# A change to a kernel

A Trainium2 kernel in raw Bass. Each change is traced through the code before it is run; then its result is given, and at the end why.

## The inputs

From the reference program:

~~~python
kernel_name = 'mk_adaln_d1_jaxref_r8_a32c88'
~~~

The reference program's inputs, by name, type and shape:

~~~text
L0_attn_hidden_states: float32 [4, 512, 512]
L0_attn_Wq: float32 [4096, 512]
L0_attn_Wkr: float32 [512, 512]
L0_attn_Wdk: float32 [512, 512]
L0_attn_Wupk: float32 [512, 512]
L0_attn_Wupv: float32 [1024, 512]
L0_attn_Wo: float32 [512, 4096]
L0_ffn_router_weight: float32 [64, 512]
L0_ffn_router_bias: float32 [64]
L0_ffn_expert_bias: float32 [64, 512]
L0_c: float32 [4, 512]
L0_wmod: float32 [512, 3072]
~~~

## The kernel

This version passes the check below. Parts that the changes do not touch are left out, as marked.

~~~python
from contextlib import ExitStack
import numpy as np
import concourse.bass as bass
from concourse import mybir
F32 = mybir.dt.float32
F32R = mybir.dt.float32r
ALU = mybir.AluOpType
ACT = mybir.ActivationFunctionType
P = 128
BATCH, SEQ, HID = 4, 512, 512
HEADS, KV, HD = 32, 8, 128
GROUP = HEADS // KV
LOW = 64
ROPE_HALF = 32
EXPERTS = 64
CH = HID // P
QT = SEQ // P
TILES = BATCH * QT
STEPS = BATCH * GROUP
NOPE = HD - 2 * ROPE_HALF
KVC = NOPE + HD
CAUSAL = P * QT * (QT + 1) // 2
SCALE = 1.0 / float(np.sqrt(np.float32(HD)))
EPS = 1e-5
MASKED = -1e30
LOWEST = -3e38
CHUNKS = ["wo0", "wo1", "wo2", "wo3", "wk", "wq0", "wv", "wq1", "wq2", "wq3"]
CHUNK_STEP = {1: [0, 1], 2: [2], 3: [3], 10: [4, 5], 11: [6], 12: [7], 13: [8], 14: [9]}
HALVES = [(3, 2), (1, 0)]
FIRST_CHUNKS = CHUNKS[4:]
def q_offset(qt):
    return P * qt * (qt + 1) // 2
KEY_ORDER = [0, 1, 3, 2]
KEY_OFFSET = {0: 0, 1: 512, 3: 896, 2: 1024}
class Mark:
    def __init__(self, ctx, nc, name, per=1, stride=STEPS, start=0):
        self.sem, self.per, self.stride, self.start = ctx.enter_context(nc.semaphore(name)), per, stride, start
    def up(self, instruction):
        instruction.then_inc(self.sem, 1)
    def wait(self, engine, t, n=None):
        g, k = t
        n = self.per if n is None else n
        constant = self.start + self.per * k + n
        if isinstance(g, int):
            value = self.per * self.stride * g + constant
            if value > 0:
                engine.wait_ge(self.sem, value)
        else:
            assert constant > 0
            engine.wait_ge(self.sem, g * (self.per * self.stride) + constant)
class Count:
    def __init__(self, ctx, nc, name):
        self.sem, self.value = ctx.enter_context(nc.semaphore(name)), 0
    def up(self, instruction, by=1):
        instruction.then_inc(self.sem, by)
        self.value += by
        return self.value
    def wait(self, engine, value=None):
        engine.wait_ge(self.sem, self.value if value is None else value)
def build(nc, A, out):
    pe, act, dve, pool, sp = nc.tensor, nc.scalar, nc.vector, nc.gpsimd, nc.sync
    ctx = ExitStack()
    with ctx:
        def mark(name, per=1, stride=STEPS, start=0):
            return Mark(ctx, nc, name, per, stride, start)
        def count(name):
            return Count(ctx, nc, name)
        base = (nc.sbuf_base + 63) // 64 * 64
        class Region:
            def __init__(self, start):
                self.at = start
            def take(self, name, shape, dt=F32):
                t = nc.alloc_sbuf_tensor_at(name, shape, dt, offset=self.at)
                self.at += (4 * int(np.prod(shape[1:])) + 31) // 32 * 32
                return t
        whole = Region(base)
        ident = whole.take("ident", [P, P])
# ... lines 78 to 82 left out
        stage = [whole.take(f"stage{i}", [P, HID]) for i in range(2)]
        attention_only = whole.at
# ... lines 85 to 90 left out
        OT = [whole.take(f"OT_{p}", [P, GROUP, SEQ], F32R) for p in ("hi", "lo")]
        PT = [whole.take(f"PT_{p}", [P, CAUSAL], F32R) for p in ("hi", "lo")]
# ... lines 93 to 96 left out
        kv_raw = whole.take("kv_raw", [P, SEQ])
        wait_slot = whole.take("wait_slot", [P, QT])
        rot_c = whole.take("rot_c", [P, SEQ])
        rot_s = whole.take("rot_s", [P, SEQ])
        row_max, neg_max, row_sum, row_inv = (
            [whole.take(f"{n}{i}", [P, QT]) for i in range(2)] for n in ("row_max", "neg_max", "row_sum", "row_inv"))
        assert whole.at <= nc.sbuf_usable_end
        pro = Region(shared)
# ... lines 105 to 122 left out
        bank = {n: ctx.enter_context(nc.psum_tensor(f"bank_{n}", [P, 512], F32))
                for n in ("ta", "tb", "s3", "s2", "s1", "q", "pv", "x")}
        wc_d = nc.dram_tensor("wc_scratch", [KV, P, CH, KVC], F32).ap()
        mod_d = nc.dram_tensor("mod_scratch", [4, BATCH, HID], F32).ap()
# ... lines 127 to 135 left out
        dve_pro, dve_mod, dve_ln, dve_xn, dve_h = (count("dve_pro"), count("dve_mod"), count("dve_ln"),
                                                   count("dve_xn"), count("dve_h"))
# ... lines 138 to 140 left out
        def load_wmod(j):
            if j >= 2:
                pe_mod.wait(sp, j - 1)
            d_wmod[j % 2].up(sp.dma_start(wmod[j % 2][:], wmod_v[j]), 16)
        def load_wup(n):
            if n >= 2:
                pe_comb.wait(act, CH * (n - 1))
            d_wup[n % 2].up(act.dma_start(wup[n % 2][:], A["wup"][n]), 16)
# ... lines 149 to 160 left out
        n = dve_pro.up(dve.tensor_scalar(c_exp[:], c_exp[:], 1.0, None, ALU.add))
        dve_pro.wait(dve, n)
        n = dve_pro.up(dve.reciprocal(c_exp[:], c_exp[:]))
        dve_pro.wait(dve, n)
        silu_ready = dve_pro.up(dve.tensor_tensor(c_silu[:], c_in[:], c_exp[:], ALU.mult))
        dve_pro.up(dve.memset(power[:], -0.5))
# ... lines 167 to 281 left out
        pool_w = mark("pool_w", 1, len(CHUNKS))
        d_w = [ctx.enter_context(nc.semaphore(f"d_w{i}")) for i in range(2)]
        parts = [2 if c == "wk" else 1 for c in CHUNKS]
        FIRST = len(FIRST_CHUNKS)
        def chunk_event(i):
            return FIRST + i
# ... lines 288 to 292 left out
        def first_dma_value(i):
            return 16 * sum(parts[4 + j] for j in range(i % 2, i + 1, 2))
# ... lines 295 to 330 left out
        pe_qp = mark("pe_qp")
# ... lines 332 to 346 left out
        dve_s = mark("dve_s", 2)
        dve_nm = mark("dve_nm", 2)
        dve_ri = mark("dve_ri", 2)
        dve_r = mark("dve_r")
# ... lines 351 to 353 left out
        dve_y = mark("dve_y", QT, BATCH, start=1)
# ... lines 355 to 358 left out
        def passes(hi_lo_a, hi_lo_b):
            return [(hi_lo_a[0], hi_lo_b[1]), (hi_lo_a[1], hi_lo_b[0]), (hi_lo_a[0], hi_lo_b[0])]
        def unit_of(t):
            return t[0], t[1] // GROUP
        def before(t, n=1):
            return t[0], t[1] - n
        def q_proj(t):
            g, k = t
            b, h = (k // GROUP) % BATCH, k % GROUP
            dve_r.wait(pe, before(t))
            if b == 0:
                i = CHUNKS.index(f"wq{h}")
                shift = 0 if k < STEPS else 1
                pool_w.wait(pe, (g, len(CHUNKS) * (shift - 1) + chunk_event(i)), 1)
            for c in range(CH):
                for n, (w, x) in enumerate(passes(wq, hT)):
                    mm = pe.matmul(bank["q"][:], w[:, h, c, :], x[:, b * CH + c, :],
                                   start=(c == 0 and n == 0), stop=(c == CH - 1 and n == 2))
            pe_qp.up(mm)
        def q_rope(t, k_first=False):
            pe_qp.wait(dve, t)
            pool_q.wait(dve, before(t))
            if t[1] % GROUP == 1 or k_first:
                pool_ka.wait(dve, unit_of(t))
            dve.tensor_tensor(rot_c[:], bank["q"][:], cos_t[:], ALU.mult)
            dve.tensor_tensor(rot_s[0:64, :], bank["q"][64:128, :], sin_t[64:128, :], ALU.mult)
            dve_r.up(dve.tensor_tensor(rot_s[64:128, :], bank["q"][0:64, :], sin_t[0:64, :], ALU.mult))
            dve_r.wait(pool, t)
            pool_a.up(pool.tensor_tensor(rot_c[:], rot_c[:], rot_s[:], ALU.add))
# ... lines 388 to 404 left out
        def k_proj(u):
            dve_y.wait(pe, before(u, 2))
            pe_k.up(project(u, wk, "wk"))
        def v_proj(u):
            act_kn.wait(pe, u)
            pe_v.up(project(u, wv, "wv"))
# ... lines 411 to 415 left out
        def k_rope(u, last_q):
            ps = bank["x"]
            pe_k.wait(dve, u)
            pool_a.wait(dve, last_q)
            dve.tensor_tensor(kv_raw[:], ps[:], cos_t[:], ALU.mult)
            dve.tensor_tensor(rot_s[0:32, :], ps[64:96, :], sin_t[64:96, :], ALU.mult)
            dve_kr.up(dve.tensor_tensor(rot_s[64:96, :], ps[0:32, :], sin_t[0:32, :], ALU.mult))
            dve_kr.wait(pool, u)
            pool_ka.up(pool.tensor_tensor(kv_raw[:], kv_raw[:], rot_s[:], ALU.add))
        def k_nope(u):
            pool_ka.wait(act, u)
            act.activation(kv_raw[32:64, :], bank["x"][32:64, :], ACT.Copy)
            act_kn.up(act.activation(kv_raw[96:128, :], bank["x"][96:128, :], ACT.Copy))
# ... lines 429 to 434 left out
        def v_transpose(u):
            act_vraw.wait(pe, u)
            for j in range(QT):
                mm = pe.transpose(bank["x"][:, j * P:(j + 1) * P], kv_raw[:, j * P:(j + 1) * P], ident[:])
            pe_vt.up(mm)
        v_flat = [w[:].rearrange("p j d -> p (j d)") for w in v]
        def v_split_hi(u):
            pe_vt.wait(act, u)
            pe_pv.wait(act, (u[0], GROUP * u[1] - 1))
            act_v.up(act.activation(v_flat[0], bank["x"][:], ACT.Copy))
        def v_split_lo(u):
            act_v.wait(dve, u)
            dve_v.up(dve.tensor_tensor(v_flat[1], bank["x"][:], v_flat[0].bitcast(F32), ALU.subtract))
        score_bank = {3: bank["s3"][:, 0:512], 2: bank["s2"][:, 0:384], 1: bank["s1"][:, 0:256],
                      0: bank["s1"][:, 256:384]}
        QUERY_ORDER = [3, 2, 1, 0]
        def scores(t):
            pool_q.wait(pe, t)
            if t[1] % GROUP == 0:
                pool_k.wait(pe, unit_of(t))
            dve_s.wait(pe, before(t))
            for qt in QUERY_ORDER:
                for n, (q, k) in enumerate(passes(qT[t[1] % 2], kT)):
                    mm = pe.matmul(score_bank[qt], q[:, qt * P:(qt + 1) * P], k[:, 0:(qt + 1) * P],
                                   start=(n == 0), stop=(n == 2))
                pe_s.up(mm)
        def row(t, qt):
            return probs[t[1] % 2][:, q_offset(qt):q_offset(qt + 1)]
        def mask_and_max(t, half):
# ... lines 464 to 473 left out
            dve_nm.up(dve.tensor_scalar(neg_max[m][:, cols], row_max[m][:, cols], -SCALE, None, ALU.mult))
        def exponentials(t, half):
            m = t[1] % 2
            dve_nm.wait(act, t, half + 1)
            for qt in HALVES[half]:
                ins = act.activation(row(t, qt), row(t, qt), ACT.Exp, bias=neg_max[m][:, qt:qt + 1], scale=SCALE,
                                     accum_out=row_sum[m][:, qt:qt + 1])
            act_exp.up(ins)
        def invert_sums(t, half):
            m = t[1] % 2
            cols = slice(HALVES[half][1], HALVES[half][0] + 1)
            act_exp.wait(dve, t, half + 1)
            dve_ri.up(dve.reciprocal(row_inv[m][:, cols], row_sum[m][:, cols]))
        def normalise(t, half):
            dve_ri.wait(act, t, half + 1)
            for qt in HALVES[half]:
                ins = act.activation(row(t, qt), row(t, qt), ACT.Copy, scale=row_inv[t[1] % 2][:, qt:qt + 1])
            if half:
                act_norm.up(ins)
        T_PARTS = [("ta", [0]), ("tb", [1, 3]), ("ta", [2])]
        def transpose_part(t, n):
            name, keys = T_PARTS[n]
            start = KEY_OFFSET[keys[0]]
            if n == 0:
                act_norm.wait(pe, t)
                dve_t.wait(pe, before(t))
            if n == 2:
                dve_t.wait(pe, t, 1)
            for kb in keys:
                for qt in range(kb, QT):
                    o = KEY_OFFSET[kb] - start + (qt - kb) * P
                    mm = pe.transpose(bank[name][:, o:o + P], row(t, qt)[:, kb * P:(kb + 1) * P], ident[:])
            pe_t.up(mm)
# ... lines 507 to 510 left out
        def split_part(t, n):
            at, size = part_range(n)
            pe_t.wait(act, t, n + 1)
            act_t.up(act.activation(PT[0][:, at:at + size], bank[T_PARTS[n][0]][:, 0:size], ACT.Copy))
            act_t.wait(dve, t, n + 1)
            dve_t.up(dve.tensor_tensor(PT[1][:, at:at + size], bank[T_PARTS[n][0]][:, 0:size],
                                       PT[0][:, at:at + size].bitcast(F32), ALU.subtract))
        def values(t, first_unit=False):
            h = t[1] % GROUP
            dve_t.wait(pe, t)
            if h == 0:
                dve_v.wait(pe, unit_of(t))
                dve_y.wait(pe, before(unit_of(t)), 3)
            else:
                dve_o.wait(pe, before(t))
            for kb in KEY_ORDER:
                for n, (a, p) in enumerate(passes(v, PT)):
                    mm = pe.matmul(bank["pv"][:, kb * P:SEQ], a[:, kb, :],
                                   p[:, KEY_OFFSET[kb]:KEY_OFFSET[kb] + (QT - kb) * P],
                                   start=(kb == 0 and n == 0), stop=(kb == KEY_ORDER[-1] and n == 2))
            pe_pv.up(mm)
        def o_split_hi(t):
            pe_pv.wait(act, t)
            act_o.up(act.activation(OT[0][:, t[1] % GROUP, :], bank["pv"][:], ACT.Copy))
        def o_split_lo(t):
            h = t[1] % GROUP
            act_o.wait(dve, t)
            dve_o.up(dve.tensor_tensor(OT[1][:, h, :], bank["pv"][:], OT[0][:, h, :].bitcast(F32), ALU.subtract))
        def out_proj(u, last=False):
            dve_o.wait(pe, (u[0], GROUP * u[1] + GROUP - 1))
            if u[1] == 0:
                pool_w.wait(pe, (u[0], chunk_event(3)), 1)
            for j in range(QT):
                ps = bank["pv" if j % 2 == 0 else "x"]
                if j == 1 and not last:
                    dve_v.wait(pe, (u[0], u[1] + 1))
                if j >= 2:
                    dve_y.wait(pe, u, j - 1)
                for h in range(GROUP):
                    for n, (o, w) in enumerate(passes(OT, wo)):
                        mm = pe.matmul(ps[:], o[:, h, j * P:(j + 1) * P], w[:, h, :],
                                       start=(h == 0 and n == 0), stop=(h == GROUP - 1 and n == 2))
                pe_op.up(mm)
        def add_out(u):
            for j in range(QT):
                ps = bank["pv" if j % 2 == 0 else "x"]
                i = (u[1] % BATCH) * QT + j
                pe_op.wait(dve, u, j + 1)
                dve_y.up(dve.tensor_tensor(y[:, i, :], ps[:], y[:, i, :], ALU.add))
        def step(g, k, last=False, first=False):
            t, u = (g, k), (g, k // GROUP)
            h = k % GROUP
            has1, has3 = not last or k + 1 < STEPS, not last or k + 3 < STEPS
            more = not last or u[1] + 1 < BATCH
            nxt1, nxt3, prev, un = (g, k + 1), (g, k + 3), (g, k - 1), (g, u[1] + 1)
            nxt2 = (g, k + 2)
            has2 = not last or k + 2 < STEPS
            transpose_part(t, 0)
            transpose_part(t, 1)
            if has1:
                scores(nxt1)
            transpose_part(t, 2)
            if has3:
                q_proj(nxt3)
            if h == 0 and not first:
                out_proj(before(u))
            if more and h == 1:
                k_proj(un)
            if more and h == 2:
                v_proj(un)
            if more and h == 3:
                v_transpose(un)
            values(t)
            split_part(t, 0)
            split_part(t, 1)
            if not first:
                o_split_hi(prev)
            if h == 0:
                v_split_hi(u)
            if more and h == 2:
                k_nope(un)
            if more and h == 3:
                v_raw(un)
            if has2 and not first:
                q_split(nxt2)
            if more and h == 2:
                k_split(un)
            split_chunks(g, k, last)
            if has1:
                mask_and_max(nxt1, 0)
                exponentials(nxt1, 0)
                mask_and_max(nxt1, 1)
            split_part(t, 2)
            if not first:
                o_split_lo(prev)
            if h == 0:
                v_split_lo(u)
            if has1:
                exponentials(nxt1, 1)
                for half in (0, 1):
                    invert_sums(nxt1, half)
                    normalise(nxt1, half)
            if has3:
                q_rope(nxt3)
            if more and h == 1:
                k_rope(un, nxt3)
            if h == 0 and not first:
                add_out(before(u))
        def split_chunks(g, k, last):
            for i in CHUNK_STEP.get(k, []):
                name = CHUNKS[i]
                if last and i >= 4:
                    continue
                def free(name=name):
                    if name[:2] == "wo":
                        pe_pv.wait(act, (g, 0))
                    elif name == "wv":
                        pe_v.wait(act, (g, BATCH - 1))
                    elif name == "wk":
                        pe_k.wait(act, (g, BATCH - 1))
                    else:
                        pe_qp.wait(act, (g, STEPS - GROUP + int(name[2])))
                chunk_split(name, i % 2, dma_value(g, i), (g, chunk_event(i)), free)
        def group_loads(g, last=False):
            for i, name in enumerate(CHUNKS):
                if last and i >= 4:
                    break
                def stage_free(i=i):
                    pool_w.wait(sp, (g, chunk_event(i) - 2), 1)
                chunk_load(g if i < 4 else g + 1, name, i % 2, stage_free)
        ready = [layer_norm(0)]
# ... lines 642 to 655 left out
        for w in d_wc:
            w.wait(sp)
        for i, name in enumerate(FIRST_CHUNKS):
            def stage_free(i=i):
                if i >= 2:
                    pool_w.wait(sp, (0, i - 2), 1)
            chunk_load(0, name, i % 2, stage_free)
            chunk_split(name, i % 2, first_dma_value(i), (0, i), lambda: None)
# ... lines 664 to 671 left out
        dve_pro.wait(dve, rot_clear)
        d_const.wait(dve)
        dve_y.wait(dve, (0, -1))
        zero = (0, 0)
        k_proj(zero)
# ... lines 677 to 686 left out
        for half in (0, 1):
            mask_and_max(zero, half)
            exponentials(zero, half)
        for half in (0, 1):
# ... lines 691 to 702 left out
        for k in range(1, STEPS):
            step(KV - 1, k, last=True)
        final = (KV - 1, STEPS - 1)
        o_split_hi(final)
        o_split_lo(final)
        out_proj((KV - 1, BATCH - 1), last=True)
        add_out((KV - 1, BATCH - 1))
        ffn = Region(attention_only)
        gate1, shift2, scale2, gate2 = (
            [ffn.take(f"{n}{b}", [P, HID]) for b in range(BATCH)] for n in ("gate1_", "shift2_", "scale2_", "gate2_"))
        experts = ffn.take("experts", [EXPERTS, HID])
        router = ffn.take("router", [P, CH, EXPERTS])
        router_bias = ffn.take("router_bias", [P, EXPERTS])
        NB = 3
        x_in = [ffn.take(f"x_in{i}", [P, HID]) for i in range(NB)]
        h2 = [ffn.take(f"h2_{i}", [P, HID]) for i in range(NB)]
        h2T = [ffn.take(f"h2T_{i}", [P, CH, P]) for i in range(NB)]
        res = [ffn.take(f"res{i}", [P, HID]) for i in range(NB)]
        bn6 = [ffn.take(f"bn6_{i}", [P, 8]) for i in range(NB)]
        small = [ffn.take(f"small{i}", [P, 16]) for i in range(NB)]
        top8 = [ffn.take(f"top8_{i}", [P, 8]) for i in range(NB)]
        logit = [ffn.take(f"logit{i}", [P, EXPERTS]) for i in range(NB)]
        rest = [ffn.take(f"rest{i}", [P, EXPERTS]) for i in range(NB)]
        weight = [ffn.take(f"weight{i}", [P, EXPERTS]) for i in range(NB)]
        weightT = [ffn.take(f"weightT{i}", [EXPERTS, P]) for i in range(NB)]
        half = ffn.take("half", [P, 1])
        assert ffn.at <= nc.sbuf_usable_end
        d_ffn, d_xin, d_out = count("d_ffn"), [count(f"d_xin{i}") for i in range(NB)], [count(f"d_out{i}") for i in range(NB)]
        f = {n: count(f"f_{n}") for n in ("dve", "pool", "act", "pe")}
        dve_y.wait(sp, (KV - 1, BATCH - 1))
        pool_w.wait(sp, (KV - 1, chunk_event(3)), 1)
        for n, tiles in enumerate((gate1, shift2, scale2, gate2)):
            for b in range(BATCH):
                d_ffn.up(sp.dma_start(tiles[b][:], mod_d[n, b:b + 1, :].broadcast_to([P, HID])), 16)
        d_ffn.up(sp.dma_start(experts[:], A["eb"]), 16)
        d_ffn.up(sp.dma_start(router[:], A["rw"]), 16)
        d_ffn.up(sp.dma_start(router_bias[:], A["rb"].broadcast_to([P, EXPERTS])), 16)
        dve_y.wait(dve, (KV - 1, BATCH - 1))
        f["dve"].up(dve.memset(half[:], -0.5))
        for e in (dve, pool, pe, act):
            dve_y.wait(e, (KV - 1, BATCH - 1))
            d_ffn.wait(e)
        def self_wait(engine, name):
            f[name].wait(engine)
        x_rows = A["x"].rearrange("(i p) n -> i p n", p=P)
        out_rows = out.rearrange("(i p) n -> i p n", p=P)
        done = {}
        def load_x(i):
            if i >= NB:
                sp.wait_ge(f["dve"].sem, done[("x1", i - NB)])
            d_xin[i % NB].up(sp.dma_start(x_in[i % NB][:], x_rows[i]), 16)
        def ffn_norm(i):
            b, m = i // QT, i % NB
            load_x(i)
            yi, s = y[:, i, :], small[m]
            f["dve"].up(dve.tensor_tensor(yi, yi, gate1[b][:], ALU.mult))
            self_wait(dve, "dve")
            d_xin[m].wait(dve)
            done[("x1", i)] = f["dve"].up(dve.tensor_tensor(yi, yi, x_in[m][:], ALU.add))
            self_wait(dve, "dve")
            if i >= NB:
                dve.wait_ge(f["dve"].sem, done[("out", i - NB)])
            f["dve"].up(dve.bn_stats(bn6[m][:, 0:6], yi))
            self_wait(dve, "dve")
            f["dve"].up(dve.bn_aggr(s[:, 0:2], bn6[m][:, 0:6]))
            f["dve"].wait(pool)
            f["pool"].up(pool.tensor_scalar(s[:, 2:3], s[:, 1:2], EPS, None, ALU.add))
            self_wait(pool, "pool")
            f["pool"].up(pool.tensor_tensor(s[:, 3:4], s[:, 2:3], half[:], ALU.pow))
            f["pool"].wait(dve)
            if i >= NB:
                dve.wait_ge(f["pe"].sem, done[("h2T", i - NB)])
            f["dve"].up(dve.tensor_scalar(h2[m][:], yi, s[:, 0:1], s[:, 3:4], ALU.subtract, ALU.mult))
            f["dve"].wait(pool)
            f["pool"].up(pool.tensor_tensor(h2[m][:], h2[m][:], scale2[b][:], ALU.mult))
            self_wait(pool, "pool")
            done[("h2", i)] = f["pool"].up(pool.tensor_tensor(h2[m][:], h2[m][:], shift2[b][:], ALU.add))
        def ffn_router(i):
            m = i % NB
            ps, pl = bank["ta" if i % 2 == 0 else "tb"], bank["s3" if i % 2 == 0 else "s2"]
            pe.wait_ge(f["pool"].sem, done[("h2", i)])
            if i >= 2:
                pe.wait_ge(f["act"].sem, done[("h2T_copy", i - 2)])
                pe.wait_ge(f["dve"].sem, done[("logit", i - 2)])
            for c in range(CH):
                mm = pe.transpose(ps[:, c * P:(c + 1) * P], h2[m][:, c * P:(c + 1) * P], ident[:])
            done[("h2T", i)] = f["pe"].up(mm)
            f["pe"].wait(act)
            done[("h2T_copy", i)] = f["act"].up(act.activation(h2T[m][:].rearrange("p c t -> p (c t)"), ps[:], ACT.Copy))
            f["act"].wait(pe)
            for c in range(CH):
                mm = pe.matmul(pl[:, 0:EXPERTS], h2T[m][:, c, :], router[:, c, :], start=(c == 0), stop=(c == CH - 1))
            done[("logits_mm", i)] = f["pe"].up(mm)
            f["pe"].wait(dve)
            s = small[m]
            done[("logit", i)] = f["dve"].up(dve.tensor_tensor_reduce(
                logit[m][:], pl[:, 0:EXPERTS], router_bias[:], 1.0, LOWEST, ALU.add, ALU.max, s[:, 4:5]))
            self_wait(dve, "dve")
            f["dve"].up(dve.tensor_scalar(s[:, 5:6], s[:, 4:5], -1.0, None, ALU.mult))
            f["dve"].wait(act)
            f["act"].up(act.activation(logit[m][:], logit[m][:], ACT.Exp, bias=s[:, 5:6], accum_out=s[:, 6:7]))
            f["act"].wait(dve)
            f["dve"].up(dve.reciprocal(s[:, 7:8], s[:, 6:7]))
            f["dve"].up(dve.max(top8[m][:], logit[m][:]))
            self_wait(dve, "dve")
            f["dve"].up(dve.match_replace(rest[m][:], top8[m][:], logit[m][:], 0.0))
            self_wait(dve, "dve")
            f["dve"].up(dve.tensor_tensor(rest[m][:], logit[m][:], rest[m][:], ALU.subtract))
            self_wait(dve, "dve")
            if i >= NB:
                dve.wait_ge(f["pe"].sem, done[("mix", i - NB)])
            done[("weight", i)] = f["dve"].up(dve.tensor_scalar(
                weight[m][:], rest[m][:], s[:, 7:8], 0.0, ALU.mult, ALU.add, accum_out=s[:, 8:9]))
        def ffn_mix(i):
            b, m = i // QT, i % NB
            pw, px = bank["s1" if i % 2 == 0 else "q"], bank["pv" if i % 2 == 0 else "x"]
            pe.wait_ge(f["dve"].sem, done[("weight", i)])
            if i >= 2:
                pe.wait_ge(f["act"].sem, done[("wT", i - 2)])
                pe.wait_ge(f["dve"].sem, done[("mixed", i - 2)])
            f["pe"].up(pe.transpose(pw[0:EXPERTS, 0:P], weight[m][:], ident[:]))
            f["pe"].wait(act)
            done[("wT", i)] = f["act"].up(act.activation(weightT[m][:], pw[0:EXPERTS, 0:P], ACT.Copy))
            f["act"].wait(pe)
            done[("mix", i)] = f["pe"].up(pe.matmul(px[:], weightT[m][:], experts[:], start=True, stop=True))
            f["pe"].wait(dve)
            s = small[m]
            dve.wait_ge(f["pool"].sem, done[("h2", i)])
            if i >= NB:
                d_out[m].wait(dve)
            done[("mixed", i)] = f["dve"].up(dve.scalar_tensor_tensor(
                out=res[m][:], in0=h2[m][:], scalar=s[:, 8:9], in1=px[:], op0=ALU.mult, op1=ALU.add))
            f["dve"].wait(pool)
            f["pool"].up(pool.tensor_tensor(res[m][:], res[m][:], gate2[b][:], ALU.mult))
            f["pool"].wait(dve)
            done[("out", i)] = f["dve"].up(dve.tensor_tensor(res[m][:], res[m][:], y[:, i, :], ALU.add))
            f["dve"].wait(sp)
            d_out[m].up(sp.dma_start(out_rows[i], res[m][:]), 16)
        for i in range(TILES + 2):
            if i < TILES:
                ffn_norm(i)
            if 1 <= i <= TILES:
                ffn_router(i - 1)
            if i >= 2:
                ffn_mix(i - 2)
        for w in d_out:
            w.wait(sp)
def kernel(L0_attn_hidden_states, L0_attn_Wq, L0_attn_Wkr, L0_attn_Wdk, L0_attn_Wupk, L0_attn_Wupv, L0_attn_Wo,
           L0_ffn_router_weight, L0_ffn_router_bias, L0_ffn_expert_bias, L0_c, L0_wmod):
    import concourse.bacc as bacc
    from concourse.bass_utils import run_bass_kernel_spmd
    def lay(a, shape=None):
        a = np.ascontiguousarray(a)
        return a if shape is None else a.reshape(shape)
    upk = np.asarray(L0_attn_Wupk).reshape(KV, NOPE, HID)
    upv = np.asarray(L0_attn_Wupv).reshape(KV, HD, HID)
    up = np.concatenate([upk, upv], axis=1).reshape(KV // 2, 2 * KVC, CH, P).transpose(0, 3, 2, 1)
    inv_freq = 1.0 / 10000.0 ** (np.arange(0, HD, 2, dtype=np.float32) / HD)
    freqs = np.outer(np.arange(SEQ, dtype=np.float32), inv_freq)
    emb = np.concatenate([freqs, freqs], axis=-1)
    sign = np.concatenate([np.ones(HD // 2, np.float32), -np.ones(HD // 2, np.float32)])[:, None]
    causal = np.zeros((P, SEQ), np.float32)
    causal[:, SEQ - P:] = np.where(np.tril(np.ones((P, P), bool)), 0.0, MASKED)
    arrays = {
        "x": lay(L0_attn_hidden_states, (BATCH * SEQ, HID)),
        "c": lay(np.asarray(L0_c).T.reshape(CH, P, BATCH).transpose(1, 0, 2)),
        "wmod": lay(L0_wmod),
        "wq": lay(np.asarray(L0_attn_Wq).reshape(HEADS, HD, CH, P).transpose(0, 3, 2, 1), (HEADS * P, HID)),
        "wkr": lay(np.asarray(L0_attn_Wkr).reshape(KV, 2 * ROPE_HALF, CH, P).transpose(0, 3, 2, 1),
                   (KV * P, CH * 2 * ROPE_HALF)),
        "wdk": lay(L0_attn_Wdk),
        "wup": lay(up),
        "wo": lay(np.asarray(L0_attn_Wo).T),
        "rw": lay(np.asarray(L0_ffn_router_weight).T.reshape(CH, P, EXPERTS).transpose(1, 0, 2)),
        "rb": lay(L0_ffn_router_bias, (1, EXPERTS)),
        "eb": lay(L0_ffn_expert_bias),
        "cos": lay(np.cos(emb).astype(np.float32).T),
        "sin": lay(np.sin(emb).astype(np.float32).T * sign),
        "mask": causal,
        "ident": np.eye(P, dtype=np.float32),
    }
    nc = bacc.Bacc("TRN2", target_bir_lowering=False, num_devices=1)
    aps = {n: nc.dram_tensor(f"in_{n}", a.shape, F32, kind="ExternalInput").ap() for n, a in arrays.items()}
    out = nc.dram_tensor("out_y", (BATCH * SEQ, HID), F32, kind="ExternalOutput").ap()
    build(nc, aps, out)
    r = run_bass_kernel_spmd(nc, [{f"in_{n}": a for n, a in arrays.items()}], core_ids=[0])
    return r.results[0]["out_y"].reshape(BATCH, SEQ, HID)
~~~

## The check

Each version is built for the chip and then run in the instruction-level simulator with its race detector on. The run must end, and the outputs must be finite and agree with the reference within bounds. A version can fail by a data race, a semaphore race, a deadlock, NaN or inf, wrong values, a read of memory that it has not written, or a refusal by the build. The simulator fills memory that was never written with NaN and refuses most reads of bytes that still belong to an earlier tile. The race detector takes semaphore waits and drains, with what follows from them, as order. Queue order serves between TensorE's matmuls and transposes, except in the row-tile case below; on another engine it does not order a compute instruction's write after an earlier compute instruction's read, whatever the distance. It also counts as data races, when nothing orders them, two engines on one PSUM bank and 32-partition quadrant, reads included; two matmuls from different row tiles of one tiling mode into one bank and quadrant; and two Pool instructions in which different Q7 cores both read or both write the same 16 partitions, the cores being counted from each operand's start partition. A wait on an engine's compute instruction covers its earlier compute instructions. Most reads of SBUF or PSUM bytes last written under another tensor's name are refused, padding included.

## Change 1, to the kernel above

~~~diff
--- before.py
+++ after.py
@@ -65,6 +65,7 @@
             return Mark(ctx, nc, name, per, stride, start)
         def count(name):
             return Count(ctx, nc, name)
+        F_RING, W_RING = 5, 4
         base = (nc.sbuf_base + 63) // 64 * 64
         class Region:
             def __init__(self, start):
@@ -81,7 +82,8 @@
         y = whole.take("y", [P, TILES, HID])
         modT = whole.take("modT", [P, 2, CH, BATCH])
         stage = [whole.take(f"stage{i}", [P, HID]) for i in range(2)]
-        attention_only = whole.at
+        hi_start = whole.at
+        lo_start = hi_start + 4 * BATCH * CH * SEQ
         hT = [whole.take(f"hT_{p}", [P, BATCH * CH, SEQ], F32R) for p in ("hi", "lo")]
         wq = [whole.take(f"wq_{p}", [P, GROUP, CH, HD], F32R) for p in ("hi", "lo")]
         wk = [whole.take(f"wk_{p}", [P, CH, HD], F32R) for p in ("hi", "lo")]
@@ -100,7 +102,29 @@
         rot_s = whole.take("rot_s", [P, SEQ])
         row_max, neg_max, row_sum, row_inv = (
             [whole.take(f"{n}{i}", [P, QT]) for i in range(2)] for n in ("row_max", "neg_max", "row_sum", "row_inv"))
+        router_bias = whole.take("router_bias", [P, EXPERTS])
+        small = [whole.take(f"small{i}", [P, 9]) for i in range(F_RING)]
+        top8 = [whole.take(f"top8_{i}", [P, 8]) for i in range(F_RING)]
+        bn6 = [whole.take(f"bn6_{i}", [P, 6]) for i in range(F_RING)]
+        minus_half = whole.take("minus_half", [P, 1])
+        h2_last = whole.take("h2_last", [P, HID])
         assert whole.at <= nc.sbuf_usable_end
+        hT_bytes = 4 * CH * SEQ
+        after0 = Region(lo_start)
+        experts = after0.take("experts", [EXPERTS, HID])
+        router = after0.take("router", [P, CH, EXPERTS])
+        logit, rest, weight = ([after0.take(f"{n}{i}", [P, EXPERTS]) for i in range(W_RING)]
+                               for n in ("logit", "rest", "weight"))
+        weightT = [after0.take(f"weightT{i}", [EXPERTS, P]) for i in range(W_RING)]
+        assert after0.at <= lo_start + hT_bytes
+        after1 = Region(lo_start + hT_bytes)
+        h2 = [after1.take(f"h2_{i}", [P, HID]) for i in range(F_RING - 1)] + [h2_last]
+        gate1, shift2, scale2, gate2 = [], [], [], []
+        for b in range(BATCH):
+            under = Region(hi_start + b * hT_bytes)
+            for tiles, n in ((gate1, "gate1"), (shift2, "shift2"), (scale2, "scale2"), (gate2, "gate2")):
+                tiles.append(under.take(f"{n}_{b}", [P, HID]))
+        x_in, h2T = stage[0], stage[1]
         pro = Region(shared)
         c_in = pro.take("c_in", [P, CH, BATCH])
         c_exp = pro.take("c_exp", [P, CH, BATCH])
@@ -536,11 +560,11 @@
             h = t[1] % GROUP
             act_o.wait(dve, t)
             dve_o.up(dve.tensor_tensor(OT[1][:, h, :], bank["pv"][:], OT[0][:, h, :].bitcast(F32), ALU.subtract))
-        def out_proj(u, last=False):
+        def out_proj(u, last=False, tiles=range(QT)):
             dve_o.wait(pe, (u[0], GROUP * u[1] + GROUP - 1))
             if u[1] == 0:
                 pool_w.wait(pe, (u[0], chunk_event(3)), 1)
-            for j in range(QT):
+            for j in tiles:
                 ps = bank["pv" if j % 2 == 0 else "x"]
                 if j == 1 and not last:
                     dve_v.wait(pe, (u[0], u[1] + 1))
@@ -551,12 +575,167 @@
                         mm = pe.matmul(ps[:], o[:, h, j * P:(j + 1) * P], w[:, h, :],
                                        start=(h == 0 and n == 0), stop=(h == GROUP - 1 and n == 2))
                 pe_op.up(mm)
-        def add_out(u):
-            for j in range(QT):
+        def add_out(u, tiles=range(QT)):
+            for j in tiles:
                 ps = bank["pv" if j % 2 == 0 else "x"]
                 i = (u[1] % BATCH) * QT + j
                 pe_op.wait(dve, u, j + 1)
                 dve_y.up(dve.tensor_tensor(y[:, i, :], ps[:], y[:, i, :], ALU.add))
+        final = (KV - 1, STEPS - 1)
+        class Tiles:
+            def __init__(self, name):
+                self.sem = ctx.enter_context(nc.semaphore(name))
+            def up(self, instruction):
+                instruction.then_inc(self.sem, 1)
+            def wait(self, engine, i):
+                if i >= 0:
+                    engine.wait_ge(self.sem, min(i, TILES - 1) + 1)
+        (gated, x1, stat, aggregated, with_eps, root, normed, scaled, shifted, transposed, h2T_copy, logits_done,
+         bias, minus_max, exp_done, top_done, replaced, chosen, weighed, wT, wT_copy, mix_done, mixed, gated2,
+         out_done) = (Tiles(f"f_{n}") for n in (
+             "gated", "x1", "stat", "aggregated", "with_eps", "root", "normed", "scaled", "shifted", "transposed",
+             "h2T", "logits", "bias", "minus_max", "exp", "top", "replaced", "chosen", "weighed", "wT", "wT_copy",
+             "mix", "mixed", "gated2", "out"))
+        d_xin, d_router = count("d_xin"), count("d_router")
+        d_rows = [count(f"d_rows{b}") for b in range(BATCH)]
+        d_out = [count(f"d_out{i}") for i in range(F_RING)]
+        x_rows = A["x"].rearrange("(i p) n -> i p n", p=P)
+        out_rows = out.rearrange("(i p) n -> i p n", p=P)
+        def real(stage):
+            def run(i, *args):
+                if 0 <= i < TILES:
+                    stage(i, *args)
+            return run
+        @real
+        def ffn_load(i):
+            b = i // QT
+            if i == 0:
+                pool_w.wait(sp, (KV - 1, chunk_event(3)), 1)
+                pe_qp.wait(sp, (KV - 1, GROUP - 1))
+                d_router.up(sp.dma_start(experts[:], A["eb"]), 16)
+                d_router.up(sp.dma_start(router[:], A["rw"]), 16)
+                d_router.up(sp.dma_start(router_bias[:], A["rb"].broadcast_to([P, EXPERTS])), 16)
+            x1.wait(sp, i - 1)
+            d_xin.up(sp.dma_start(x_in[:], x_rows[i]), 16)
+            if i % QT == 0:
+                load_rows(b + 1)
+        def load_rows(b):
+            if b < BATCH:
+                pe_qp.wait(sp, (KV - 1, GROUP * b + GROUP - 1))
+                for n, tiles in enumerate((gate1, shift2, scale2, gate2)):
+                    d_rows[b].up(sp.dma_start(tiles[b][:], mod_d[n, b:b + 1, :].broadcast_to([P, HID])), 16)
+        @real
+        def ffn_gate(i):
+            b, j = i // QT, i % QT
+            d_rows[b].wait(pool, 64)
+            dve_y.wait(pool, (KV - 1, b), j + 1)
+            gated.up(pool.tensor_tensor(y[:, i, :], y[:, i, :], gate1[b][:], ALU.mult))
+        @real
+        def ffn_x1(i):
+            gated.wait(dve, i)
+            d_xin.wait(dve, 16 * (i + 1))
+            x1.up(dve.tensor_tensor(y[:, i, :], y[:, i, :], x_in[:], ALU.add))
+        @real
+        def ffn_stats(i):
+            m = i % F_RING
+            x1.wait(dve, i)
+            mixed.wait(dve, i - F_RING)
+            stat.up(dve.bn_stats(bn6[m][:], y[:, i, :]))
+            stat.wait(dve, i)
+            aggregated.up(dve.bn_aggr(small[m][:, 0:2], bn6[m][:]))
+            aggregated.wait(pool, i)
+            with_eps.up(pool.tensor_scalar(small[m][:, 2:3], small[m][:, 1:2], EPS, None, ALU.add))
+            with_eps.wait(pool, i)
+            root.up(pool.tensor_tensor(small[m][:, 3:4], small[m][:, 2:3], minus_half[:], ALU.pow))
+        @real
+        def ffn_norm(i):
+            b, m = i // QT, i % F_RING
+            root.wait(dve, i)
+            if i == 0:
+                pe_qp.wait(dve, (KV - 1, 2 * GROUP - 1))
+            if i >= F_RING:
+                d_out[m].wait(dve, 16 * (i // F_RING))
+            normed.up(dve.tensor_scalar(h2[m][:], y[:, i, :], small[m][:, 0:1], small[m][:, 3:4],
+                                        ALU.subtract, ALU.mult))
+            normed.wait(pool, i)
+            scaled.up(pool.tensor_tensor(h2[m][:], h2[m][:], scale2[b][:], ALU.mult))
+            scaled.wait(pool, i)
+            shifted.up(pool.tensor_tensor(h2[m][:], h2[m][:], shift2[b][:], ALU.add))
+        @real
+        def ffn_transpose(i, ps):
+            shifted.wait(pe, i)
+            for c in range(CH):
+                mm = pe.transpose(bank[ps][:, c * P:(c + 1) * P], h2[i % F_RING][:, c * P:(c + 1) * P], ident[:])
+            transposed.up(mm)
+        @real
+        def ffn_h2T(i, ps):
+            transposed.wait(act, i)
+            logits_done.wait(act, i - 1)
+            h2T_copy.up(act.activation(h2T[:], bank[ps][:], ACT.Copy))
+        @real
+        def ffn_logits(i, ps):
+            h2T_copy.wait(pe, i)
+            d_router.wait(pe, 48)
+            for c in range(CH):
+                mm = pe.matmul(bank[ps][:, 0:EXPERTS], h2T[:, c * P:(c + 1) * P], router[:, c, :],
+                               start=(c == 0), stop=(c == CH - 1))
+            logits_done.up(mm)
+        @real
+        def ffn_bias(i, ps):
+            s, w = small[i % F_RING], i % W_RING
+            logits_done.wait(dve, i)
+            chosen.wait(dve, i - W_RING)
+            d_router.wait(dve, 48)
+            bias.up(dve.tensor_tensor_reduce(logit[w][:], bank[ps][:, 0:EXPERTS], router_bias[:], 1.0, LOWEST,
+                                             ALU.add, ALU.max, s[:, 4:5]))
+            bias.wait(dve, i)
+            minus_max.up(dve.tensor_scalar(s[:, 5:6], s[:, 4:5], -1.0, None, ALU.mult))
+        @real
+        def ffn_exp(i):
+            s, w = small[i % F_RING], i % W_RING
+            minus_max.wait(act, i)
+            exp_done.up(act.activation(logit[w][:], logit[w][:], ACT.Exp, bias=s[:, 5:6], accum_out=s[:, 6:7]))
+        @real
+        def ffn_top(i):
+            s, w, t8 = small[i % F_RING], i % W_RING, top8[i % F_RING]
+            exp_done.wait(dve, i)
+            weighed.wait(dve, i - W_RING)
+            dve.reciprocal(s[:, 7:8], s[:, 6:7])
+            top_done.up(dve.max(t8[:], logit[w][:]))
+            top_done.wait(dve, i)
+            replaced.up(dve.match_replace(rest[w][:], t8[:], logit[w][:], 0.0))
+            replaced.wait(dve, i)
+            chosen.up(dve.tensor_tensor(rest[w][:], logit[w][:], rest[w][:], ALU.subtract))
+            chosen.wait(dve, i)
+            wT.wait(dve, i - W_RING)
+            weighed.up(dve.tensor_scalar(weight[w][:], rest[w][:], s[:, 7:8], 0.0, ALU.mult, ALU.add,
+                                         accum_out=s[:, 8:9]))
+        @real
+        def ffn_weights_T(i, ps):
+            weighed.wait(pe, i)
+            wT.up(pe.transpose(bank[ps][0:EXPERTS, 0:P], weight[i % W_RING][:], ident[:]))
+        @real
+        def ffn_weights_copy(i, ps):
+            wT.wait(act, i)
+            mix_done.wait(act, i - W_RING)
+            wT_copy.up(act.activation(weightT[i % W_RING][:], bank[ps][0:EXPERTS, 0:P], ACT.Copy))
+        @real
+        def ffn_mix(i, ps):
+            wT_copy.wait(pe, i)
+            mix_done.up(pe.matmul(bank[ps][:], weightT[i % W_RING][:], experts[:], start=True, stop=True))
+        @real
+        def ffn_out(i, ps):
+            b, m = i // QT, i % F_RING
+            mix_done.wait(dve, i)
+            shifted.wait(dve, i)
+            mixed.up(dve.scalar_tensor_tensor(out=h2[m][:], in0=h2[m][:], scalar=small[m][:, 8:9],
+                                              in1=bank[ps][:], op0=ALU.mult, op1=ALU.add))
+            mixed.wait(pool, i)
+            gated2.up(pool.tensor_tensor(h2[m][:], h2[m][:], gate2[b][:], ALU.mult))
+            gated2.wait(pool, i)
+            out_done.up(pool.tensor_tensor(h2[m][:], h2[m][:], y[:, i, :], ALU.add))
+            out_done.wait(act, i)
+            d_out[m].up(act.dma_start(out_rows[i], h2[m][:]), 16)
         def step(g, k, last=False, first=False):
             t, u = (g, k), (g, k // GROUP)
             h = k % GROUP
@@ -565,12 +744,19 @@
             nxt1, nxt3, prev, un = (g, k + 1), (g, k + 3), (g, k - 1), (g, u[1] + 1)
             nxt2 = (g, k + 2)
             has2 = not last or k + 2 < STEPS
+            n = k - GROUP - 1 if last and k > GROUP else None
             transpose_part(t, 0)
             transpose_part(t, 1)
             if has1:
+                if n is not None:
+                    bias.wait(pe, n - 3)
+                    wT_copy.wait(pe, n - 4)
+                    mixed.wait(pe, n - 5)
                 scores(nxt1)
             transpose_part(t, 2)
             if has3:
+                if n is not None:
+                    h2T_copy.wait(pe, n - 2)
                 q_proj(nxt3)
             if h == 0 and not first:
                 out_proj(before(u))
@@ -580,9 +766,21 @@
                 v_proj(un)
             if more and h == 3:
                 v_transpose(un)
+            if n is not None:
+                dve_s.wait(pe, nxt1 if has1 else t)
+                ffn_logits(n - 2, "s2")
+                ffn_weights_T(n - 3, "s1")
+                ffn_mix(n - 4, "s3")
             values(t)
+            if n is not None:
+                dve_r.wait(pe, nxt3 if has3 else final)
+                h2T_copy.wait(pe, n - 2)
+                ffn_transpose(n - 1, "q")
             split_part(t, 0)
             split_part(t, 1)
+            if n is not None:
+                ffn_exp(n - 3)
+                ffn_h2T(n - 2, "q")
             if not first:
                 o_split_hi(prev)
             if h == 0:
@@ -605,6 +803,9 @@
                 o_split_lo(prev)
             if h == 0:
                 v_split_lo(u)
+            if n is not None:
+                ffn_top(n - 3)
+                ffn_norm(n - 1)
             if has1:
                 exponentials(nxt1, 1)
                 for half in (0, 1):
@@ -616,6 +817,16 @@
                 k_rope(un, nxt3)
             if h == 0 and not first:
                 add_out(before(u))
+            if n is not None:
+                ffn_bias(n - 2, "s2")
+                ffn_weights_copy(n - 3, "s1")
+                ffn_out(n - 4, "s3")
+            if n is not None:
+                ffn_x1(n)
+                ffn_stats(n)
+            if last and k >= GROUP:
+                ffn_gate(k - GROUP)
+                ffn_load(k - GROUP)
         def split_chunks(g, k, last):
             for i in CHUNK_STEP.get(k, []):
                 name = CHUNKS[i]
@@ -669,7 +880,9 @@
             for w in d_mod + d_wc:
                 w.wait(e)
         rot_clear = dve_pro.up(dve.memset(rot_s[:], 0.0))
+        half_ready = dve_pro.up(dve.memset(minus_half[:], -0.5))
         dve_pro.wait(dve, rot_clear)
+        dve_pro.wait(pool, half_ready)
         d_const.wait(dve)
         dve_y.wait(dve, (0, -1))
         zero = (0, 0)
@@ -700,151 +913,36 @@
             for k in range(1, STEPS + 1):
                 step(g, k)
         group_loads(KV - 1, last=True)
+        load_rows(0)
         for k in range(1, STEPS):
             step(KV - 1, k, last=True)
-        final = (KV - 1, STEPS - 1)
         o_split_hi(final)
         o_split_lo(final)
-        out_proj((KV - 1, BATCH - 1), last=True)
-        add_out((KV - 1, BATCH - 1))
-        ffn = Region(attention_only)
-        gate1, shift2, scale2, gate2 = (
-            [ffn.take(f"{n}{b}", [P, HID]) for b in range(BATCH)] for n in ("gate1_", "shift2_", "scale2_", "gate2_"))
-        experts = ffn.take("experts", [EXPERTS, HID])
-        router = ffn.take("router", [P, CH, EXPERTS])
-        router_bias = ffn.take("router_bias", [P, EXPERTS])
-        NB = 3
-        x_in = [ffn.take(f"x_in{i}", [P, HID]) for i in range(NB)]
-        h2 = [ffn.take(f"h2_{i}", [P, HID]) for i in range(NB)]
-        h2T = [ffn.take(f"h2T_{i}", [P, CH, P]) for i in range(NB)]
-        res = [ffn.take(f"res{i}", [P, HID]) for i in range(NB)]
-        bn6 = [ffn.take(f"bn6_{i}", [P, 8]) for i in range(NB)]
-        small = [ffn.take(f"small{i}", [P, 16]) for i in range(NB)]
-        top8 = [ffn.take(f"top8_{i}", [P, 8]) for i in range(NB)]
-        logit = [ffn.take(f"logit{i}", [P, EXPERTS]) for i in range(NB)]
-        rest = [ffn.take(f"rest{i}", [P, EXPERTS]) for i in range(NB)]
-        weight = [ffn.take(f"weight{i}", [P, EXPERTS]) for i in range(NB)]
-        weightT = [ffn.take(f"weightT{i}", [EXPERTS, P]) for i in range(NB)]
-        half = ffn.take("half", [P, 1])
-        assert ffn.at <= nc.sbuf_usable_end
-        d_ffn, d_xin, d_out = count("d_ffn"), [count(f"d_xin{i}") for i in range(NB)], [count(f"d_out{i}") for i in range(NB)]
-        f = {n: count(f"f_{n}") for n in ("dve", "pool", "act", "pe")}
-        dve_y.wait(sp, (KV - 1, BATCH - 1))
-        pool_w.wait(sp, (KV - 1, chunk_event(3)), 1)
-        for n, tiles in enumerate((gate1, shift2, scale2, gate2)):
-            for b in range(BATCH):
-                d_ffn.up(sp.dma_start(tiles[b][:], mod_d[n, b:b + 1, :].broadcast_to([P, HID])), 16)
-        d_ffn.up(sp.dma_start(experts[:], A["eb"]), 16)
-        d_ffn.up(sp.dma_start(router[:], A["rw"]), 16)
-        d_ffn.up(sp.dma_start(router_bias[:], A["rb"].broadcast_to([P, EXPERTS])), 16)
-        dve_y.wait(dve, (KV - 1, BATCH - 1))
-        f["dve"].up(dve.memset(half[:], -0.5))
-        for e in (dve, pool, pe, act):
-            dve_y.wait(e, (KV - 1, BATCH - 1))
-            d_ffn.wait(e)
-        def self_wait(engine, name):
-            f[name].wait(engine)
-        x_rows = A["x"].rearrange("(i p) n -> i p n", p=P)
-        out_rows = out.rearrange("(i p) n -> i p n", p=P)
-        done = {}
-        def load_x(i):
-            if i >= NB:
-                sp.wait_ge(f["dve"].sem, done[("x1", i - NB)])
-            d_xin[i % NB].up(sp.dma_start(x_in[i % NB][:], x_rows[i]), 16)
-        def ffn_norm(i):
-            b, m = i // QT, i % NB
-            load_x(i)
-            yi, s = y[:, i, :], small[m]
-            f["dve"].up(dve.tensor_tensor(yi, yi, gate1[b][:], ALU.mult))
-            self_wait(dve, "dve")
-            d_xin[m].wait(dve)
-            done[("x1", i)] = f["dve"].up(dve.tensor_tensor(yi, yi, x_in[m][:], ALU.add))
-            self_wait(dve, "dve")
-            if i >= NB:
-                dve.wait_ge(f["dve"].sem, done[("out", i - NB)])
-            f["dve"].up(dve.bn_stats(bn6[m][:, 0:6], yi))
-            self_wait(dve, "dve")
-            f["dve"].up(dve.bn_aggr(s[:, 0:2], bn6[m][:, 0:6]))
-            f["dve"].wait(pool)
-            f["pool"].up(pool.tensor_scalar(s[:, 2:3], s[:, 1:2], EPS, None, ALU.add))
-            self_wait(pool, "pool")
-            f["pool"].up(pool.tensor_tensor(s[:, 3:4], s[:, 2:3], half[:], ALU.pow))
-            f["pool"].wait(dve)
-            if i >= NB:
-                dve.wait_ge(f["pe"].sem, done[("h2T", i - NB)])
-            f["dve"].up(dve.tensor_scalar(h2[m][:], yi, s[:, 0:1], s[:, 3:4], ALU.subtract, ALU.mult))
-            f["dve"].wait(pool)
-            f["pool"].up(pool.tensor_tensor(h2[m][:], h2[m][:], scale2[b][:], ALU.mult))
-            self_wait(pool, "pool")
-            done[("h2", i)] = f["pool"].up(pool.tensor_tensor(h2[m][:], h2[m][:], shift2[b][:], ALU.add))
-        def ffn_router(i):
-            m = i % NB
-            ps, pl = bank["ta" if i % 2 == 0 else "tb"], bank["s3" if i % 2 == 0 else "s2"]
-            pe.wait_ge(f["pool"].sem, done[("h2", i)])
-            if i >= 2:
-                pe.wait_ge(f["act"].sem, done[("h2T_copy", i - 2)])
-                pe.wait_ge(f["dve"].sem, done[("logit", i - 2)])
-            for c in range(CH):
-                mm = pe.transpose(ps[:, c * P:(c + 1) * P], h2[m][:, c * P:(c + 1) * P], ident[:])
-            done[("h2T", i)] = f["pe"].up(mm)
-            f["pe"].wait(act)
-            done[("h2T_copy", i)] = f["act"].up(act.activation(h2T[m][:].rearrange("p c t -> p (c t)"), ps[:], ACT.Copy))
-            f["act"].wait(pe)
-            for c in range(CH):
-                mm = pe.matmul(pl[:, 0:EXPERTS], h2T[m][:, c, :], router[:, c, :], start=(c == 0), stop=(c == CH - 1))
-            done[("logits_mm", i)] = f["pe"].up(mm)
-            f["pe"].wait(dve)
-            s = small[m]
-            done[("logit", i)] = f["dve"].up(dve.tensor_tensor_reduce(
-                logit[m][:], pl[:, 0:EXPERTS], router_bias[:], 1.0, LOWEST, ALU.add, ALU.max, s[:, 4:5]))
-            self_wait(dve, "dve")
-            f["dve"].up(dve.tensor_scalar(s[:, 5:6], s[:, 4:5], -1.0, None, ALU.mult))
-            f["dve"].wait(act)
-            f["act"].up(act.activation(logit[m][:], logit[m][:], ACT.Exp, bias=s[:, 5:6], accum_out=s[:, 6:7]))
-            f["act"].wait(dve)
-            f["dve"].up(dve.reciprocal(s[:, 7:8], s[:, 6:7]))
-            f["dve"].up(dve.max(top8[m][:], logit[m][:]))
-            self_wait(dve, "dve")
-            f["dve"].up(dve.match_replace(rest[m][:], top8[m][:], logit[m][:], 0.0))
-            self_wait(dve, "dve")
-            f["dve"].up(dve.tensor_tensor(rest[m][:], logit[m][:], rest[m][:], ALU.subtract))
-            self_wait(dve, "dve")
-            if i >= NB:
-                dve.wait_ge(f["pe"].sem, done[("mix", i - NB)])
-            done[("weight", i)] = f["dve"].up(dve.tensor_scalar(
-                weight[m][:], rest[m][:], s[:, 7:8], 0.0, ALU.mult, ALU.add, accum_out=s[:, 8:9]))
-        def ffn_mix(i):
-            b, m = i // QT, i % NB
-            pw, px = bank["s1" if i % 2 == 0 else "q"], bank["pv" if i % 2 == 0 else "x"]
-            pe.wait_ge(f["dve"].sem, done[("weight", i)])
-            if i >= 2:
-                pe.wait_ge(f["act"].sem, done[("wT", i - 2)])
-                pe.wait_ge(f["dve"].sem, done[("mixed", i - 2)])
-            f["pe"].up(pe.transpose(pw[0:EXPERTS, 0:P], weight[m][:], ident[:]))
-            f["pe"].wait(act)
-            done[("wT", i)] = f["act"].up(act.activation(weightT[m][:], pw[0:EXPERTS, 0:P], ACT.Copy))
-            f["act"].wait(pe)
-            done[("mix", i)] = f["pe"].up(pe.matmul(px[:], weightT[m][:], experts[:], start=True, stop=True))
-            f["pe"].wait(dve)
-            s = small[m]
-            dve.wait_ge(f["pool"].sem, done[("h2", i)])
-            if i >= NB:
-                d_out[m].wait(dve)
-            done[("mixed", i)] = f["dve"].up(dve.scalar_tensor_tensor(
-                out=res[m][:], in0=h2[m][:], scalar=s[:, 8:9], in1=px[:], op0=ALU.mult, op1=ALU.add))
-            f["dve"].wait(pool)
-            f["pool"].up(pool.tensor_tensor(res[m][:], res[m][:], gate2[b][:], ALU.mult))
-            f["pool"].wait(dve)
-            done[("out", i)] = f["dve"].up(dve.tensor_tensor(res[m][:], res[m][:], y[:, i, :], ALU.add))
-            f["dve"].wait(sp)
-            d_out[m].up(sp.dma_start(out_rows[i], res[m][:]), 16)
-        for i in range(TILES + 2):
-            if i < TILES:
-                ffn_norm(i)
-            if 1 <= i <= TILES:
-                ffn_router(i - 1)
-            if i >= 2:
-                ffn_mix(i - 2)
+        last_unit = (KV - 1, BATCH - 1)
+        for n in range(TILES - GROUP - 1, TILES + 4):
+            j = n - (TILES - GROUP - 1)
+            if j < QT:
+                out_proj(last_unit, tiles=[j], last=True)
+                add_out(last_unit, tiles=[j])
+            ffn_exp(n - 3)
+            ffn_h2T(n - 2, "q")
+            ffn_top(n - 3)
+            ffn_norm(n - 1)
+            bias.wait(pe, n - 3)
+            ffn_logits(n - 2, "s2")
+            wT_copy.wait(pe, n - 4)
+            ffn_weights_T(n - 3, "s1")
+            mixed.wait(pe, n - 5)
+            ffn_mix(n - 4, "s3")
+            h2T_copy.wait(pe, n - 2)
+            ffn_transpose(n - 1, "q")
+            ffn_bias(n - 2, "s2")
+            ffn_weights_copy(n - 3, "s1")
+            ffn_out(n - 4, "s3")
+            ffn_x1(n)
+            ffn_stats(n)
+            ffn_gate(n + 1)
+            ffn_load(n + 1)
         for w in d_out:
             w.wait(sp)
 def kernel(L0_attn_hidden_states, L0_attn_Wq, L0_attn_Wkr, L0_attn_Wdk, L0_attn_Wupk, L0_attn_Wupv, L0_attn_Wo,
~~~

### Trace

1. Diff, in order.
- `F_RING, W_RING = 5, 4`.
- `hi_start`/`lo_start` replace `attention_only`.
- New tail tensors: `router_bias`, `small`, `top8`, `bn6`, `minus_half`, `h2_last`.
- Overlays: `experts`, `router`, `logit`/`rest`/`weight`/`weightT` on lo batch 0; `h2` on lo batch 1; gate, shift and scale rows on hi batches; `x_in`, `h2T` on `stage`.
- `out_proj`/`add_out` gain `tiles`.
- `Tiles` semaphores and FFN stage functions.
- `step` interleaves FFN work on banks s1, s2, s3, q.
- `minus_half` memset and a Pool wait.
- Serial FFN removed; `load_rows(0)` and a drain loop added.

2. Space in the overlays. `hT_bytes` = 4·4·512 = 8192; one hT half is 32768, so `lo_start` is right. After0: 2048 + 1024 + 3·4·256 + 4·512 = 8192, exactly the limit. After1: four h2 of 2048 = 8192. Each hi batch holds four rows of 2048. All fit.

3. Space at the end. Growth is 256 + 5·64 + 5·32 + 5·32 + 32 + 2048 = 2976 bytes. Several `take` lines are omitted, so the exact total cannot be formed; the widths imply a tight fit. This stays a residual risk only.

4. Overlay timing. Does a DMA overwrite hT while PE reads it? `load_rows(b)` waits `pe_qp` for (7, 4b+3), the last q projection of batch b. K and V of unit b were issued earlier on PE, so that wait covers them. The experts/router load waits (7,3); `ffn_norm(0)` waits (7,7) for lo batch 1. `logit` is first written after `logits_done`, `weightT` after `wT`. Closed.

5. Stage overlay. The last loads are wo2 in stage[0] and wo3 in stage[1]. SP waits `pool_w` for `chunk_event(3)`. `chunk_split` is left out, but the printed stage reuse rests on that counter. Act writes `h2T` only after `transposed`, which follows `shifted` on Pool, behind the wo3 split. `x_in` reuse waits `x1(i-1)`. `mod_d` is read after `pe_qp` (7,3), long after DVE's waits on the scratch DMAs in the partly printed setup loop. Closed.

6. Indices. Last-group k=4: gate(0), load(0). k=5: n=0, x1(0), stats(0), then gate(1), load(1). k=10: n=5, norm(4), transpose(4), logits(3), top(2), mix(1), out(1). k=15: n=10. The drain runs n=11..19; gate(12) follows add_out tile j=0 at n=11, whose y index is 12. Gate(15) is at n=14, j=3. At n=19 mix(15) and out(15) finish. `min(i, TILES-1)+1` clamps the waits beyond 15. Closed.

7. Banks in the middle, n=5. `scores(nxt1)` waits bias(2), wT_copy(1), mixed(0): the readers of s2, s1, s3 from step n=4. Then `dve_s.wait(pe, nxt1)` holds the FFN writes until both mask halves have read. On q: `q_proj(nxt3)` waits h2T_copy(3); `ffn_transpose(4)` waits `dve_r` of nxt3 and h2T_copy(3). Closed.

8. At k=15 `has1` is false, so the three bank waits are skipped. Does logits(8) hit s2 while bias(7) reads it? It waits h2T_copy(8). Act issued that after `ffn_exp(7)`, which waited minus_max(7), itself after bias(7). Weights_T(7) into s1 needs wT_copy(6): an earlier Act instruction than h2T_copy(8), hence covered. Mix(6) into s3 needs mixed(5): PE has waited weighed(7), later on DVE than mixed(5). All three close transitively. The `has3` guard is harmless, since `ffn_transpose` repeats h2T_copy and `final` is already roped.

9. Deadlock inside a step. PE's logits(n-2) needs h2T(n-2) on Act, which needs last step's transpose and minus_max. Weights_T needs weighed(n-3) on DVE, after mask_and_max, split 2 and, at h=0, v_split_lo; none needs a later PE instruction. Transpose(n-1) needs `dve_r`, from q_rope after norm and invert_sums; those need Act exponentials and q_proj, all issued earlier. At h=0, `out_proj` j=1 needs v_split_lo, which precedes ffn_top; j≥2 needs add_out, which precedes bias and out on DVE. Act's final wait for out_done(n-4) follows Pool's gated2, needing DVE mixed and PE mix; neither needs Act later. SP's load_rows(1) at k=4 waits pe_qp(7,7), produced in step 4. No cycle.

10. Ring reuse. h2 slot: norm(i) waits 16·(i//5) on `d_out[m]`, and that DMA follows mix and hence the transposes. norm(5) wants 16 from out(0), issued at n=4; norm(5) is at n=6. small/bn6: `mixed(i-5)`, later than all other readers. logit: chosen(i-4); rest: weighed(i-4); weight: wT(i-4); weightT: mix_done(i-4). top8 at distance 5 is behind those DVE waits. `dve.reciprocal` carries no increment, but waiting `chosen` covers it before s[:,7:8] is used. Closed.

11. DMA counts. The Trainium skill's DMA page says only the full 16 per DMA means landed. `d_router` waits 48 for three, `d_rows` 64 for four, `d_xin` has one in flight. Partial increments cannot satisfy a wait. Row tiles are read on Pool alone, which waited `d_rows`; PE reaches experts after its d_router wait.

12. y and legality. Gate waits dve_y for tile j, x1 waits gated, out_done on Pool follows mixed(i), after x1. The PSUM page of the Trainium skill bars GpSimd from PSUM: Pool's new operands are all SBUF. `minus_half` is written after the prologue waits and Pool waits half_ready. Small's nine columns are each written before being read, as are top8 and bn6's six.

13. Drain loop. At n=11 `out_proj` writes pv after `dve_o` final; j=1 writes x, whose earlier DVE readers that wait covers; j=2 waits dve_y 1. Bank waits bias, wT_copy, mixed stand before each FFN write. The final SP waits take full d_out values.

14. Weighing: no fault stands. The riskiest access is the k=15 write of s1, s2, s3 without the guarded waits, closed by `h2T_copy.wait(pe, i)` and `weighed.wait(pe, i)`. Remaining doubt is the untotalled SBUF and the omitted lines. Forecast: it should pass.

Verdict before the run: it passes the check (chance of passing: 80 in 100).

### Result

The version passed the check.

## Why change 1 passed

A near version deadlocked:

~~~text
DeadlockException: Deadlock detected!
simulate(): machine quiescent with 47 timeline(s) still parked — deadlock:
  core 0 I-5560: parked on SemWait { wait: SyncWait { sync_type: semaphore, id: 161, ant_name: Some("dve_y"), wait_mode: sem_ge_imm, wait_value: Some(118), wait_reg: None }, receive_overhead_ns: 29 }
  core 0 I-5578: parked on DeviceAc
~~~

From that version to this one:

~~~diff
--- before.py
+++ after.py
@@ -590,5 +590,5 @@
             def wait(self, engine, i):
                 if i >= 0:
-                    engine.wait_ge(self.sem, i + 1)
+                    engine.wait_ge(self.sem, min(i, TILES - 1) + 1)
         (gated, x1, stat, aggregated, with_eps, root, normed, scaled, shifted, transposed, h2T_copy, logits_done,
          bias, minus_max, exp_done, top_done, replaced, chosen, weighed, wT, wT_copy, mix_done, mixed, gated2,
@@ -816,10 +816,10 @@
             if more and h == 1:
                 k_rope(un, nxt3)
+            if h == 0 and not first:
+                add_out(before(u))
             if n is not None:
                 ffn_bias(n - 2, "s2")
                 ffn_weights_copy(n - 3, "s1")
                 ffn_out(n - 4, "s3")
-            if h == 0 and not first:
-                add_out(before(u))
             if n is not None:
                 ffn_x1(n)
@@ -935,5 +935,5 @@
             mixed.wait(pe, n - 5)
             ffn_mix(n - 4, "s3")
-            h2T_copy.wait(pe, min(n - 2, TILES - 1))
+            h2T_copy.wait(pe, n - 2)
             ffn_transpose(n - 1, "q")
             ffn_bias(n - 2, "s2")
~~~

The easiest place to break is DVE order at `h == 0` in the last group. PE runs `out_proj(before(u))` before `ffn_logits(n - 2, "s2")`, and tile j=2 executes `dve_y.wait(pe, u, j - 1)`, so it needs the first add of `add_out`. DVE's `ffn_bias` waits `logits_done`. In the passing version `add_out(before(u))` stands ahead of `ffn_bias`, so DVE frees PE first.

In the near version it stood after `ffn_out`. Step k=4 has n None, so the first meeting is k=8, n=3. `logits_done.wait(dve, 1)` needs 2, and only logits(0) has counted. logits(1) sits behind `out_proj((7, 1))` on PE, whose j=2 wait is 16·7 + 1 + 4·1 + 1 = 118. Each engine waits for the other.

The message shows a `dve_y` wait for 118. That is likely this PE wait, but Pool's `ffn_gate(4)` in the same step asks for the same value, and the message names no engine. Either way the missing increment is the one `add_out` gives.

The rule comes from the code: in-order queues on PE and DVE with crossed waits deadlock, whatever the timing.

On a chip. No chip run of this version is shown, and a pass in the simulator leaves that open.

The trace in hindsight. The forecast was right. Step 9 decided it: "j≥2 needs add_out, which precedes bias and out on DVE" is the order whose reversal the near run shows deadlocking. Steps 7 and 8 recount correctly: at n=5 the waits are bias(2), wT_copy(1), mixed(0), and at k=15 the unguarded writes are covered through h2T_copy(8) and weighed(7). The sums 8192 and 2976 also hold. Step 3 left the SBUF total open and step 5 leaned on the left-out `chunk_split`; the pass settles the fit and, in the simulator, the stage reuse.

To carry over. When a second pipeline is interleaved into existing engine queues, check for each added wait that the older work feeding the other engine's earlier instruction is issued ahead of it, at the first step where both waits occur.
